# A change to a kernel

A Trainium2 kernel in raw Bass. Each change is traced through the code before it is run; then its result is given, and at the end why.

## The inputs

The reference program's inputs, by name, type and shape:

~~~text
x: float32 [8, 64, 128, 128]
L0_conv_w0: float32 [64, 64, 3, 3]
L0_conv_b0: float32 [64]
L0_conv_w1: float32 [64, 1, 3, 3]
L0_conv_b1: float32 [64]
L0_conv_w2: float32 [1, 1, 3]
L0_conv_b2: float32 [1]
L0_conv_w3: float32 [576, 64, 1, 1]
L0_conv_b3: float32 [576]
L0_conv_wf: float32 [64, 64, 3, 3]
L0_conv_bf: float32 [64]
L1_conv_weights1: float32 [64, 64, 32, 32]
L1_conv_refine_weights1: float32 [64, 64, 32, 32]
L2_conv_alpha: float32 [9]
L2_conv_beta: float32 [1]
L2_conv_kernels: float32 [8, 3, 3]
L3_conv_K: float32 [1, 1, 9, 9]
~~~

## The kernel

This version passes the check below. Parts that the changes do not touch are left out, as marked.

~~~python
from contextlib import ExitStack
import concourse.bass as bass
from concourse import mybir
B, C, H, W = 8, 64, 128, 128
P = 128
G = 32
F = 32
EPS = 1e-5
def layer0_statistics(nc, t):
    F32 = mybir.dt.float32
    ALU = mybir.AluOpType
    ACT = mybir.ActivationFunctionType
    AX = mybir.AxisListType.X
    with ExitStack() as ctx:
        def sb(name, shape, dt=F32):
            return ctx.enter_context(nc.sbuf_tensor(name, shape, dt))
        def sem(name):
            return ctx.enter_context(nc.semaphore(name))
# ... lines 19 to 31 left out
        D = sb("st_d", [P, 3, B])
# ... lines 33 to 51 left out
        const_in = sem("st_const_in")
# ... lines 53 to 64 left out
        block = ctx.enter_context(nc.Block())
        halves = t.x.rearrange("b c (h r) w -> b h c (r w)", h=2)
        @block.sync
        def _(sp):
            for q in range(NCH):
                for h in range(2):
                    sp.dma_start(XC[C * h:C * h + C, q, :], halves[0, h, :, q * CH * W:(q + 1) * CH * W])\
                        .then_inc(chunk_in[q], 16)
            with sp.Fori(1, B) as b:
                for q in range(NCH):
                    sp.wait_ge(chunk_used, b * NCH + (q + 1 - NCH))
                    for h in range(2):
                        sp.dma_start(XC[C * h:C * h + C, q, :], halves[b, h, :, q * CH * W:(q + 1) * CH * W])\
                            .then_inc(chunk_in[q], 16)
# ... lines 79 to 98 left out
        def _(pe):
            pe.wait_ge(chain, C_EX)
            pe.matmul(pg[:, :], grp[:, :], EX[:, :, :].rearrange("p a b -> p (a b)"), start=True, stop=True)\
                .then_inc(group_done, 1)
            pe.wait_ge(chain, C_V)
            for k in range(9):
                last = pe.matmul(pm[:, :], taps[:, k, :], V[:, k, :], start=(k == 0), stop=(k == 8))
            last.then_inc(mean_done, 1)
            pe.wait_ge(xm_done, 1)
            pe.matmul(px[:, :], band[:, :], XM[:, :], start=True, stop=True).then_inc(x2_done, 1)
            pe.wait_ge(x2_out, 2)
            for k in range(9):
                last = pe.matmul(p3[:, k * B:(k + 1) * B], t.w3f[:, k, :], X2[:, :], start=True, stop=True)
            last.then_inc(b3_done, 1)
# ... lines 113 to 192 left out
def wait(eng, sem, value):
    if not isinstance(value, int) or value > 0:
        eng.wait_ge(sem, value)
def layer0_convolutions(nc, t):
# ... lines 197 to 205 left out
    RING = 8
    LO = slice(0, C)
    UP = slice(C, P)
    with ExitStack() as ctx:
        def sb(name, shape, dt=F32):
            return ctx.enter_context(nc.sbuf_tensor(name, shape, dt))
        def sem(name):
            return ctx.enter_context(nc.semaphore(name))
# ... lines 214 to 238 left out
        p3 = [ctx.enter_context(nc.psum_tensor(f"c_p3{s}", [P, SL * W], F32)) for s in range(3)]
        pf = [ctx.enter_context(nc.psum_tensor(f"c_pf{s}", [P, SL * W], F32)) for s in range(2)]
        const_in = sem("c_const_in")
        ws_in = sem("c_ws_in")
        cleared = sem("c_cleared")
# ... lines 244 to 268 left out
        block = ctx.enter_context(nc.Block())
# ... lines 270 to 272 left out
        def at(tile, pairs=SL, off=0):
# ... lines 274 to 504 left out
CT = 4
TILES_C = C // CT
MODES = F // 2 * F
def of_sample(tensor, b):
    if isinstance(b, int):
        return tensor[:, b]
    ap = tensor[:, bass.ds(b, 1)]
    return ap.rearrange("p o a c -> p (o a) c") if len(ap.shape) == 4 else ap.rearrange("p o a -> p (o a)")
class Chain:
    def __init__(self, eng, sem, length, turn):
        self.eng, self.sem, self.base, self.n, self.length = eng, sem, turn * length, 0, length
# ... lines 516 to 551 left out
def forward_rows(pe, psum, x, basis, q):
    for c in range(CT):
        last = pe.matmul(psum[:, c * P:(c + 1) * P], x[:, CT * q + c, :], basis[:, :], start=True, stop=True)
    return last
def forward_columns(pe, psum, T, basis):
    for u in range(F):
        half, u1 = divmod(u, F // 2)
        for k in range(4):
            last = pe.matmul(psum[C * half:C * half + C, u1 * F:(u1 + 1) * F], T[:, k * F + u, :],
                             basis[:, k, :], start=(k == 0), stop=(k == 3))
    return last
def tile_of_T(T, psum, q):
    return (T[:, :, CT * q:CT * q + CT],
            psum[:, :].rearrange("p (c k) -> p k c", c=CT))
class Mixing:
# ... lines 567 to 575 left out
        self.out_done = sem(f"{name}_out_done")
        self.stored = [sem(f"{name}_stored{s}") for s in range(2)]
    def load(self, sp, weights, q):
        s = q % 2
        if q >= 2:
            sp.wait_ge(self.pe_done, 16 * (q - 1))
        for half in range(2):
            x = F // 2 * half + 4 * q
            sp.dma_start(self.wt[s][C * half:C * half + C, :, :],
                         weights[:, :, x:x + 4, :].rearrange("i o x y -> i o (x y)")).then_inc(self.w_in[s], 16)
# ... lines 586 to 605 left out
    def multiply(self, pe, q):
# ... lines 607 to 609 left out
        for n in range(self.QM // self.EIGHT):
# ... lines 611 to 614 left out
            for j in range(self.EIGHT):
                m = n * self.EIGHT + j
                last = pe.matmul(bank[0:2 * B, C * j:C * j + C], self.hd[:, s, m, :], self.wt[s][:, :, m],
                                 start=True, stop=True)
            last.then_inc(self.pe_done, 1)
    def take(self, dve, q, add):
# ... lines 621 to 625 left out
        for n in range(16):
            at = 16 * q + n
            dve.wait_ge(self.pe_done, at + 1)
            bank = self.banks[at % len(self.banks)]
            dst = self.out[s][:, n * 512:(n + 1) * 512]
# ... lines 631 to 635 left out
def layer1_analyse(nc, t):
# ... lines 637 to 639 left out
    with ExitStack() as ctx:
        def sb(name, shape, dt=F32):
            return ctx.enter_context(nc.sbuf_tensor(name, shape, dt))
        def sem(name):
            return ctx.enter_context(nc.semaphore(name))
        def pb(name):
            return ctx.enter_context(nc.psum_tensor(name, [P, 512], F32))
        X = sb("a_x", [P, 2, C, W])
        T = sb("a_t", [P, P, C])
        HM = sb("a_h", [P, B, MODES])
        WT = sb("a_w", [P, 2, C, 128])
        HD = sb("a_hd", [P, 2, 128, 2 * B])
        rows_basis = sb("a_rows", [P, P])
        cols_basis = sb("a_cols", [P, 4, F])
# ... lines 654 to 658 left out
        SC = sb("a_sc", [P, 2, G])
        SCX = sb("a_scx", [1, 2, G, 2])
        SCP = sb("a_scp", [P, 2])
        pT = [pb(f"a_pt{i}") for i in range(4)]
        pH = pb("a_ph")
        pS = ctx.enter_context(nc.psum_tensor("a_ps", [P, 4 * G], F32))
        pP = ctx.enter_context(nc.psum_tensor("a_pp", [P, 2], F32))
        const_in = sem("a_const_in")
        ones_set = sem("a_ones_set")
        cleared = sem("a_cleared")
        x_in = [[sem(f"a_x_in{s}{h}") for h in range(2)] for s in range(2)]
# ... lines 670 to 678 left out
        rows_done = sem("a_rows_done")
        t_out = sem("a_t_out")
        cols_done = sem("a_cols_done")
        h_out = sem("a_h_out")
        mix = Mixing(nc, ctx, sb, sem, "a_mix", HD, [WT[:, s, :, :] for s in range(2)],
                     [X[0:2 * B, s, :, :].rearrange("p c w -> p (c w)") for s in range(2)], pT)
        NT = TILES_C
        LEAD = 4
        SUMS_AT, STD_AT = 9, 11
        block = ctx.enter_context(nc.Block())
        x1 = t.x1.rearrange("b c h w -> b h c w")
        @block.sync
        def _(sp):
            def load(b, s):
                for c in range(0, C, 8):
                    sp.dma_start(X[:, s, c:c + 8, :], x1[b, :, c:c + 8, :]).then_inc(x_in[s][c // 32], 16)
# ... lines 695 to 714 left out
        def _(act):
            def body(b):
                for q in range(NT):
                    act.wait_ge(rows_done, NT * b + (q + 1))
                    if q == 0 and not isinstance(b, int):
                        act.wait_ge(cols_done, b)
                    dst, src = tile_of_T(T, pT[q % 4], q)
                    act.activation(dst, src, ACT.Copy).then_inc(t_out, 1)
                    if q == STD_AT:
                        act.wait_ge(chain, CHAIN * b + CHAIN_VAR)
                        act.activation(st.std[:, :], st.var[:, :], ACT.Sqrt).then_inc(std_done, 1)
                act.wait_ge(scp_done, b + 1)
                if not isinstance(b, int):
                    act.wait_ge(h_out, b)
                act.activation(shift_modes[:, :], ones_modes[:, :], ACT.Copy, scale=SCP[:, 1:2])\
                    .then_inc(shift_done, 1)
            act.nop().then_inc(t_out, 4)
            act.wait_ge(const_in, 48)
            body(0)
            with act.Fori(1, B) as b:
                body(b)
        @block.tensor
        def _(pe):
            def columns(b):
                pe.wait_ge(t_out, NT * b + (NT + 4))
                if not isinstance(b, int):
                    pe.wait_ge(h_out, b)
                forward_columns(pe, pH, T, cols_basis).then_inc(cols_done, 1)
            def body(b, s, before):
                for q in range(NT):
                    if q % 8 == 0:
                        pe.wait_ge(x_in[s][q // 8], 64 * (b // 2) + 64)
# ... lines 747 to 752 left out
                    pe.wait_ge(t_out, NT * b + (q + 1))
                    forward_rows(pe, pT[q % 4], X[:, s, :, :], rows_basis, q).then_inc(rows_done, 1)
                pe.wait_ge(expanded, b + 1)
                for half in range(2):
                    for k in range(2):
                        last = pe.matmul(pP[C * half:C * half + C, k:k + 1],
                                         SCX[:, k, :, :].rearrange("p g e -> p (g e)"), one[:, :],
                                         start=True, stop=True)
                last.then_inc(turned, 1)
            pe.wait_ge(const_in, 48)
# ... lines 763 to 768 left out
            pe.wait_ge(h_out, B - 1)
            columns(B - 1)
            pe.wait_ge(t_out, NT * B + 4)
# ... lines 772 to 774 left out
        def _(dve):
            def modes(b):
                dve.wait_ge(cols_done, b + 1)
                dve.wait_ge(shift_done, b + 1)
                dve.scalar_tensor_tensor(of_sample(HM, b), pH[:, :], SCP[:, 0:1], shift_modes[:, :],
                                         ALU.mult, ALU.add).then_inc(h_out, 1)
                dve.wait_ge(h_out, b + 1)
            def body(b, s, before):
                for g in range(G):
                    if g % 16 == 0:
                        dve.wait_ge(x_in[s][g // 16], 64 * (b // 2) + 64)
                    last = dve.bn_stats(st.bn[:, g, :], X[:, s, 2 * g:2 * g + 2, :].rearrange("p c w -> p (c w)"))
                last.then_inc(bn_done, 1)
# ... lines 788 to 792 left out
                scale, shift = SC[:, 0, :], SC[:, 1, :]
                dve.tensor_copy(scale, st.r[:, :]).then_inc(scale_done, 1)
# ... lines 795 to 797 left out
                for e in range(2):
                    last = dve.tensor_copy(SCX[:, :, :, e], SC[0:1, :, :])
                last.then_inc(expanded, 1)
# ... lines 801 to 806 left out
            dve.memset(HD[:, :, :, :], 0.0).then_inc(cleared, 1)
            dve.wait_ge(cleared, 1)
# ... lines 809 to 814 left out
            for q in range(2):
                mix.spread(dve, HM, q)
            for q in range(mix.CHUNKS):
                mix.take(dve, q, False)
                if q + 2 < mix.CHUNKS:
                    mix.spread(dve, HM, q + 2)
def inverse_columns(pe, psum, O, basis, q):
# ... lines 822 to 840 stand in the diff
        def sem(name):
            return ctx.enter_context(nc.semaphore(name))
# ... lines 843 to 872 stand in the diff
        masked = sem("r_masked")
        rows_done = sem("r_rows_done")
        t_out = sem("r_t_out")
# ... lines 876 to 911 stand in the diff
                mix.load(sp, t.refine1, q)
                mix.store(sp, t.o_sum, q - 2)
                mix.load_old(sp, t.o_ht, q)
            for q in range(mix.CHUNKS - 2, mix.CHUNKS):
                mix.store(sp, t.o_sum, q)
            for s in range(2):
# ... lines 918 to 1023 stand in the diff
                mix.take(dve, q, True)
                if q + 2 < mix.CHUNKS:
                    mix.spread(dve, HM, q + 2)
# ... lines 1027 to 1035 left out
def layers2_and_3(nc, t):
# ... lines 1037 to 1041 left out
    PAD = S3 // 2
    NT = TILES_C
    HALF = NT // 2
    RING = 4
    with ExitStack() as ctx:
        def sb(name, shape, dt=F32):
            return ctx.enter_context(nc.sbuf_tensor(name, shape, dt))
        def sem(name):
            return ctx.enter_context(nc.semaphore(name))
        def pb(name):
            return ctx.enter_context(nc.psum_tensor(name, [P, 512], F32))
# ... lines 1053 to 1058 stand in the diff
        BF = {2: sb("s_b2", [P, S2, P]), 3: sb("s_b3", [P, S3, P])}
        BH = {2: sb("s_bh2", [P, S2, P], F32R), 3: sb("s_bh3", [P, S3, P], F32R)}
# ... lines 1061 to 1064 left out
        stencils = sb("s_stencils", [P, 8, S2 * S2])
        K2 = sb("s_k2", [P, S2 * S2])
# ... lines 1067 to 1072 stand in the diff
        pZ = [pb(f"s_pz{i}") for i in range(2)]
        pA = [pb(f"s_pa{i}") for i in range(2)]
        pC = [pb(f"s_pc{i}") for i in range(3)]
        pS = ctx.enter_context(nc.psum_tensor("s_ps", [P, 4 * G], F32))
        bases_in = sem("s_bases_in")
        const_in = sem("s_const_in")
        cleared = sem("s_cleared")
# ... lines 1080 to 1089 stand in the diff
        chain = {n: sem(f"s_chain{n}") for n in (2, 3)}
        sums_done = {n: sem(f"s_sums_done{n}") for n in (2, 3)}
# ... lines 1092 to 1096 left out
        out_done = sem("s_out_done")
        stored = [[sem(f"s_stored{s}{q}") for q in range(4)] for s in range(2)]
        block = ctx.enter_context(nc.Block())
# ... lines 1100 to 1112 stand in the diff
        def _(sp):
            for dst, src in ((inv_cols[:, :], t.inv_cols), (inv_rows[:, :], t.inv_rows)):
                sp.dma_start(dst, src).then_inc(bases_in, 16)
            sp.wait_ge(cleared, 1)
            load_diagonal(sp, O, t.o_sum, 0, o_in)
            for dst, src in ((shifts[:, :, :], t.shifts), (alpha[:, :], t.alpha),
                             (beta[:, :], t.beta),
                             (stencils[:, :, :].rearrange("p a k -> p (a k)"), t.stencils),
                             (BF[3][:, :, :], t.band3)):
# ... lines 1122 to 1128 stand in the diff
                if here and not (isinstance(b, int) and b == B - 1):
                    sp.wait_ge(icols_done, NT * b + NT)
                    load_diagonal(sp, O, t.o_sum, b + 1, o_in)
                for q in range(4):
                    if before:
                        sp.wait_ge(out_done, NT * (b - 1) + (4 * q + 4))
                        for c in range(16 * q, 16 * q + 16, 8):
                            sp.dma_start(out[b - 1, :, c:c + 8, :], X[:, 1 - s, c:c + 8, :]).then_inc(stored[1 - s][q], 16)
                    if here and not (isinstance(b, int) and b == B - 1):
# ... lines 1138 to 1144 stand in the diff
        def normalised_tiles(act, n, b, s, tiles):
            for q in tiles:
                at, g = NT * b + q, 2 * q
                if q >= 2:
                    act.wait_ge(gl_done[n], NT * b + (q - 1))
                for i in range(2):
                    last = act.activation(GN[n][:, q % 2, 2 * i:2 * i + 2, PAD:PAD + W],
                                          X[:, s, CT * q + 2 * i:CT * q + 2 * i + 2, :], ACT.Identity,
                                          scale=SC[n][:, s, 0, g + i:g + i + 1], bias=SC[n][:, s, 1, g + i:g + i + 1])
                last.then_inc(g_done[n], 1)
                act.wait_ge(g_done[n], 2 * NT * b + (2 * q + 1))
                if q >= RING:
                    act.wait_ge(conv_done[n], NT * b + (q + 1 - RING))
                act.activation(GH[n][:, q % RING, :, :], GN[n][:, q % 2, :, :], ACT.Copy).then_inc(g_done[n], 1)
        @block.scalar
        def _(act):
            def std(n, b):
                act.wait_ge(chain[n], CHAIN * b + CHAIN_VAR)
                act.activation(ST[n].std[:, :], ST[n].var[:, :], ACT.Sqrt).then_inc(std_done[n], 1)
# ... lines 1164 to 1173 stand in the diff
                    normalised_tiles(act, 3, b - 1, 1 - s, range(2, 5))
                if here:
                    std(2, b)
                if before:
                    normalised_tiles(act, 3, b - 1, 1 - s, range(5, HALF + 2))
                if here:
# ... lines 1180 to 1183 left out
                if here:
                    std(3, b)
                if before:
                    normalised_tiles(act, 3, b - 1, 1 - s, range(HALF + 4, NT))
                if here:
                    act.wait_ge(scale_done[3], b + 1)
                    if before:
# ... lines 1191 to 1201 stand in the diff
                for q in tiles:
                    pool.wait_ge(g_done[n], 2 * NT * b + (2 * q + 2))
# ... lines 1204 to 1209 stand in the diff
                    low_parts(2, b, range(NT))
                if before:
# ... lines 1212 to 1221 stand in the diff
                pe.wait_ge(chain[n], CHAIN * b + CHAIN_SUMS)
                pe.matmul(pS[:, :], ones[:, :], ST[n].sums[:, :, :].rearrange("p a g -> p (a g)"), start=True,
                          stop=True).then_inc(sums_done[n], 1)
            def convolve(n, b, tiles, banks, taken):
                size = {2: S2, 3: S3}[n]
                off = PAD - size // 2
                for q in tiles:
                    bank = banks[q % len(banks)]
                    pe.wait_ge(gl_done[n], NT * b + (q + 1))
                    if q >= len(banks):
                        pe.wait_ge(taken, NT * b + (q + 1 - len(banks)))
                    for dx in range(size):
                        for k, (w, g) in enumerate(((BH, GH), (BH, GL), (BL, GH))):
# ... lines 1235 to 1261 stand in the diff
                        pe.wait_ge(b_lo, 2)
                    convolve(2, b, range(NT), pA, x_sum[3])
                if before:
                    convolve(3, b - 1, range(HALF, HALF + 1), pC, out_done)
# ... lines 1266 to 1274 stand in the diff
                x = tile_of(s, q)
                dve.tensor_tensor(x, x, bank[:, :], ALU.add).then_inc(x_sum[n], 1)
            def tile_statistics(n, b, s, q):
                dve.wait_ge(x_sum[n], NT * b + (q + 1))
                for g in (2 * q, 2 * q + 1):
                    last = dve.bn_stats(ST[n].bn[:, g, :], X[:, s, 2 * g:2 * g + 2, :].rearrange("p c w -> p (c w)"))
                if q == NT - 1:
                    last.then_inc(bn_done[n], 1)
            def scales(n, b, s):
                dve.wait_ge(bn_done[n], b + 1)
                step = Chain(dve, chain[n], CHAIN, b)
                group_scale_steps(dve, step, ST[n], sums_done[n], pS, std_done[n], ST[n].std, b)
                dve.tensor_copy(SC[n][:, s, 0, :], ST[n].r[:, :])
                dve.scalar_tensor_tensor(SC[n][:, s, 1, :], ST[n].ms[:, 0:G], -1.0, ST[n].r[:, :], ALU.mult, ALU.mult)\
                    .then_inc(scale_done[n], 1)
                dve.wait_ge(scale_done[n], b + 1)
            def results(b, s, tiles):
                for q in tiles:
                    x = tile_of(s, q)
                    dve.wait_ge(conv_done[3], NT * b + (q + 1))
                    dve.tensor_tensor(x, x, pC[q % 3][:, :], ALU.add).then_inc(out_done, 1)
            def body(b, s, here, before):
# ... lines 1297 to 1304 stand in the diff
                            tile_statistics(2, b, s, q - 1)
                    scales(2, b, s)
                if before:
                    results(b - 1, 1 - s, range(HALF))
                if here:
# ... lines 1310 to 1318 left out
            dve.memset(O[:, :, :], 0.0).then_inc(cleared, 1)
# ... lines 1320 to 1324 left out
            dve.wait_ge(const_in, 16 * 5)
# ... lines 1326 to 1330 left out
            step(dve.tensor_scalar(K2[:, :], stencils[:, 0, :], alpha[:, 0:1], None, ALU.mult))
            for a in range(1, 8):
                step(dve.scalar_tensor_tensor(K2[:, :], stencils[:, a, :], alpha[:, a:a + 1], K2[:, :],
                                              ALU.mult, ALU.add))
            step(dve.tensor_scalar(small[:, 0:1], alpha[:, 8:9], -1.0 / 9.0, None, ALU.mult))
            step(dve.tensor_tensor(small[:, 1:2], alpha[:, 8:9], beta[:, :], ALU.add))
            step(dve.tensor_scalar(K2[:, :], K2[:, :], small[:, 0:1], None, ALU.add))
# ... lines 1338 to 1344 stand in the diff
    for d in range(2):
        for row_in in range(2):
            for row_out in range(2):
                dy = 2 * d + row_in - row_out
                if 0 <= dy < 3:
                    for dx in range(3):
                        blocks[row_in, :, 3 * d + dx, row_out, :] = w[:, :, dy, dx].T
# ... lines 1352 to 1410 left out
def stencil_arrays(alpha, beta, kernels, k3):
    import numpy as np
    flat = {"alpha": alpha, "beta": beta, "stencils": kernels}
# ... lines 1414 to 1429 left out
def conv_stack_kernel(nc, *args):
    F32 = mybir.dt.float32
    t = Arrays(args)
    t.x1 = nc.dram_tensor("x1", (B, C, H, W), F32, kind="Internal").ap()
    t.o_ht = nc.dram_tensor("o_ht", (2 * B, MODES, C), F32, kind="Internal").ap()
    t.o_sum = nc.dram_tensor("o_sum", (2 * B, MODES, C), F32, kind="Internal").ap()
    with ExitStack() as ctx:
        t.gn0 = ctx.enter_context(nc.sbuf_tensor("gn0", [P, 4, B], F32))
        t.b3p = ctx.enter_context(nc.sbuf_tensor("b3p", [P, B, 9], F32))
        t.w3f = ctx.enter_context(nc.sbuf_tensor("w3f", [P, 9, P], F32))
# ... lines 1440 to 1469 left out
~~~

## The check

Each version is built for the chip and then run in the instruction-level simulator with its race detector on. The run must end, and the outputs must be finite and agree with the reference within bounds. A version can fail by a data race, a semaphore race, a deadlock, NaN or inf, wrong values, a read of memory that it has not written, or a refusal by the build. The simulator fills memory that was never written with NaN and refuses most reads of bytes that still belong to an earlier tile.

## Change 1, to the kernel above

~~~diff
--- before.py
+++ after.py
@@ -822,19 +822,31 @@
     for c in range(CT):
         last = pe.matmul(psum[:, c * W:(c + 1) * W], O[:, :, CT * q + c], basis[:, :], start=True, stop=True)
     return last
-def inverse_rows(pe, psum, Z, basis):
-    return pe.matmul(psum[:, :], basis[:, :], Z, start=True, stop=True)
+def inverse_rows(pe, psum, ZH, ZL, basis):
+    pe.matmul(psum[:, :], basis[:, 0, :], ZH, start=True, stop=False)
+    pe.matmul(psum[:, :], basis[:, 0, :], ZL, start=False, stop=False)
+    return pe.matmul(psum[:, :], basis[:, 1, :], ZH, start=False, stop=True)
 def load_diagonal(sp, O, o_ht, b, sem):
     src = o_ht.rearrange("(h b) (u v) o -> b h v u o", h=2, v=F)
     for k in range(4):
         for half in range(2):
             u = F * k + F // 2 * half
             sp.dma_start(O[F * k:F * k + F, u:u + F // 2, :], src[b, half, :, :, :]).then_inc(sem, 16)
+def sample_steps(eng, body):
+    body(0, 0, True, False)
+    with eng.Fori(0, B // 2 - 1) as bb:
+        for u in range(2):
+            body(2 * bb + (1 + u), (1 + u) % 2, True, True)
+    body(B - 1, (B - 1) % 2, True, True)
+    body(B, B % 2, False, True)
 def layer1_refine(nc, t):
     F32 = mybir.dt.float32
+    F32R = mybir.dt.float32r
     ALU = mybir.AluOpType
     ACT = mybir.ActivationFunctionType
     ERR_TH = 0.1
+    ZRING = 4
+    DRING = 4
     with ExitStack() as ctx:
         def sb(name, shape, dt=F32):
             return ctx.enter_context(nc.sbuf_tensor(name, shape, dt))
@@ -843,30 +855,35 @@
         def pb(name):
             return ctx.enter_context(nc.psum_tensor(name, [P, 512], F32))
         X = sb("r_x", [P, 2, C, W])
-        O = sb("r_o", [P, P, C])
+        O = [sb(f"r_o{s}", [P, P, C]) for s in range(2)]
         T = sb("r_t", [P, P, C])
         HM = sb("r_h", [P, B, MODES])
-        WT = sb("r_w", [P, C, 128])
-        HD = sb("r_hd", [P, 2, 128, 2 * B])
-        Z = sb("r_z", [P, 2, CT * W])
-        D = sb("r_d", [P, 3, CT * W])
+        HD = T[:, 0:2 * 128 * 2 * B // C, :].rearrange("p a c -> p (a c)")\
+            .rearrange("p (s m k) -> p s m k", s=2, k=2 * B)
+        ZH = sb("r_zh", [P, ZRING, CT * W], F32R)
+        ZL = sb("r_zl", [P, ZRING, CT * W], F32R)
+        D = sb("r_d", [P, DRING, CT * W])
         SC = sb("r_sc", [P, 2, 2, G])
         rows_basis = sb("r_rows", [P, P])
         cols_basis = sb("r_cols", [P, 4, F])
         inv_cols = sb("r_icols", [P, W])
         inv_rows = sb("r_irows", [P, P])
+        inv_parts = sb("r_iparts", [P, 2, P], F32R)
         pZ = [pb(f"r_pz{i}") for i in range(2)]
         pR = [pb(f"r_pr{i}") for i in range(2)]
-        pT = [pb(f"r_pt{i}") for i in range(3)]
+        pT = [pb(f"r_pt{i}") for i in range(2)]
         pH = pb("r_ph")
-        const_in = sem("r_const_in")
+        inv_in = sem("r_inv_in")
+        fwd_in = sem("r_fwd_in")
         cleared = sem("r_cleared")
-        x_in = [sem(f"r_x_in{s}") for s in range(2)]
-        o_in = sem("r_o_in")
+        x_in = [[sem(f"r_x_in{s}{h}") for h in range(2)] for s in range(2)]
+        o_in = [sem(f"r_o_in{s}") for s in range(2)]
         sc_ready = sem("r_sc_ready")
         norm_done = sem("r_norm_done")
+        basis_split = sem("r_basis_split")
         icols_done = sem("r_icols_done")
-        z_out = sem("r_z_out")
+        zh_out = sem("r_zh_out")
+        zl_out = sem("r_zl_out")
         irows_done = sem("r_irows_done")
         diff_done = sem("r_diff_done")
         abs_done = sem("r_abs_done")
@@ -876,36 +893,53 @@
         cols_done = sem("r_cols_done")
         h_out = sem("r_h_out")
         mix = Mixing(nc, ctx, sb, sem, "r_mix", HD,
-                     [WT, O[:, :, :].rearrange("p a b -> p (a b)").rearrange("p (o m) -> p o m", o=C)],
+                     [o[:, :, :].rearrange("p a b -> p (a b)").rearrange("p (o m) -> p o m", o=C) for o in O],
                      [X[0:2 * B, s, :, :].rearrange("p c w -> p (c w)") for s in range(2)], [*pT, *pR])
         NT = TILES_C
         block = ctx.enter_context(nc.Block())
         x1 = t.x1.rearrange("b c h w -> b h c w")
+        INV, MASK, FWD, TO_T = 2, 3, 5, 6
+        def tile_at(b, s, here, before, q, lag):
+            n = q - lag
+            if n >= 0:
+                return (b, s, n) if here else None
+            return (b - 1, 1 - s, n + NT) if before else None
+        def flat(s, n):
+            return X[:, s, CT * n:CT * n + CT, :].rearrange("p c w -> p (c w)")
         @block.sync
         def _(sp):
-            for dst, src in ((rows_basis[:, :], t.fwd_rows), (cols_basis[:, :, :], t.fwd_cols),
-                             (inv_cols[:, :], t.inv_cols), (inv_rows[:, :], t.inv_rows)):
-                sp.dma_start(dst, src).then_inc(const_in, 16)
             def load(b, s):
                 for c in range(0, C, 8):
-                    sp.dma_start(X[:, s, c:c + 8, :], x1[b, :, c:c + 8, :]).then_inc(x_in[s], 16)
+                    sp.dma_start(X[:, s, c:c + 8, :], x1[b, :, c:c + 8, :]).then_inc(x_in[s][c // 32], 16)
+            for dst, src in ((inv_cols[:, :], t.inv_cols), (inv_rows[:, :], t.inv_rows)):
+                sp.dma_start(dst, src).then_inc(inv_in, 16)
+            sp.wait_ge(cleared, 1)
+            load_diagonal(sp, O[0], t.o_ht, 0, o_in[0])
             load(0, 0)
-            sp.wait_ge(cleared, 1)
-            load_diagonal(sp, O, t.o_ht, 0, o_in)
+            for dst, src in ((rows_basis[:, :], t.fwd_rows), (cols_basis[:, :, :], t.fwd_cols)):
+                sp.dma_start(dst, src).then_inc(fwd_in, 16)
             load(1, 1)
+            sp.wait_ge(cleared, 1 + NT)
+            load_diagonal(sp, O[1], t.o_ht, 1, o_in[1])
+            def next_diagonal(b, s):
+                sp.wait_ge(icols_done, NT * b + NT)
+                load_diagonal(sp, O[s], t.o_ht, b + 2, o_in[s])
+            def next_x(b, s):
+                sp.wait_ge(rows_done, NT * b)
+                load(b + 1, 1 - s)
+            next_diagonal(0, 0)
+            next_x(1, 1)
+            next_diagonal(1, 1)
+            with sp.Fori(1, B // 2 - 1) as bb:
+                for s in range(2):
+                    next_x(2 * bb + s, s)
+                    next_diagonal(2 * bb + s, s)
+            next_x(B - 2, 0)
+            sp.wait_ge(icols_done, NT * (B - 1))
             mix.load(sp, t.refine1, 0)
-            def body(b, s, load_x):
-                sp.wait_ge(icols_done, NT * b + NT)
-                load_diagonal(sp, O, t.o_ht, b + 1, o_in)
-                if load_x:
-                    sp.wait_ge(rows_done, NT * b + NT)
-                    load(b + 2, s)
-            with sp.Fori(0, B // 2 - 1) as bb:
-                for s in range(2):
-                    body(2 * bb + s, s, True)
-            body(B - 2, 0, False)
+            sp.wait_ge(icols_done, NT * B)
+            mix.load(sp, t.refine1, 1)
             sp.wait_ge(rows_done, NT * B)
-            mix.load(sp, t.refine1, 1)
             mix.load_old(sp, t.o_ht, 0)
             mix.load_old(sp, t.o_ht, 1)
             for q in range(2, mix.CHUNKS):
@@ -918,106 +952,100 @@
                 sp.wait_ge(mix.stored[s], 32)
         @block.scalar
         def _(act):
-            def normalise(b, s, q):
-                for g in (2 * q, 2 * q + 1):
-                    last = act.activation(X[:, s, 2 * g:2 * g + 2, :], X[:, s, 2 * g:2 * g + 2, :], ACT.Identity,
-                                          scale=SC[:, s, 0, g:g + 1], bias=SC[:, s, 1, g:g + 1])
-                last.then_inc(norm_done, 1)
-            def body(b, s, more):
-                if more:
-                    act.wait_ge(sc_ready, b + 2)
-                    act.wait_ge(x_in[1 - s], 128 * ((b + 1) // 2) + 128)
-                act.wait_ge(cols_done, b + 1)
-                for q in range(NT + 5):
-                    if q < NT:
+            def body(b, s, here, before):
+                if here:
+                    act.wait_ge(sc_ready, b + 1)
+                for q in range(NT if here else INV):
+                    if here:
                         act.wait_ge(icols_done, NT * b + (q + 1))
-                        if q >= 2:
-                            act.wait_ge(irows_done, NT * b + (q - 1))
-                        act.activation(Z[:, q % 2, :], pZ[q % 2][:, :], ACT.Copy).then_inc(z_out, 1)
-                    if 0 <= q - 2 < NT:
-                        n = q - 2
-                        act.wait_ge(diff_done, NT * b + (n + 1))
-                        act.activation(D[:, n % 3, :], D[:, n % 3, :], ACT.Abs).then_inc(abs_done, 1)
-                    if q < NT and more:
-                        normalise(b + 1, 1 - s, q)
-                    if 0 <= q - 5 < NT:
-                        n = q - 5
-                        act.wait_ge(rows_done, NT * b + (n + 1))
-                        dst, src = tile_of_T(T, pT[n % 3], n)
-                        act.activation(dst, src, ACT.Copy).then_inc(t_out, 1)
-            act.wait_ge(sc_ready, 1)
-            act.wait_ge(x_in[0], 128)
-            for q in range(NT):
-                normalise(0, 0, q)
-            with act.Fori(0, B // 2 - 1) as bb:
-                for s in range(2):
-                    body(2 * bb + s, s, True)
-            body(B - 2, 0, True)
-            body(B - 1, 1, False)
+                        wait(act, irows_done, NT * b + (q + 1 - ZRING))
+                        act.activation(ZH[:, q % ZRING, :], pZ[q % 2][:, :], ACT.Copy).then_inc(zh_out, 1)
+                        if q % 8 == 0:
+                            act.wait_ge(x_in[s][q // 8], 64 * (b // 2) + 64)
+                        for g in (2 * q, 2 * q + 1):
+                            last = act.activation(X[:, s, 2 * g:2 * g + 2, :], X[:, s, 2 * g:2 * g + 2, :], ACT.Identity,
+                                                  scale=SC[:, s, 0, g:g + 1], bias=SC[:, s, 1, g:g + 1])
+                        last.then_inc(norm_done, 1)
+                    if at := tile_at(b, s, here, before, q, INV):
+                        b1, _, n = at
+                        act.wait_ge(diff_done, NT * b1 + (n + 1))
+                        act.activation(D[:, n % DRING, :], D[:, n % DRING, :], ACT.Abs).then_inc(abs_done, 1)
+            act.wait_ge(inv_in, 32)
+            act.activation(inv_parts[:, 0, :], inv_rows[:, :], ACT.Copy).then_inc(basis_split, 1)
+            sample_steps(act, body)
         @block.tensor
         def _(pe):
-            def body(b, s):
-                pe.wait_ge(o_in, 128 * b + 128)
-                for q in range(NT + 4):
-                    if q < NT:
-                        if q >= 2:
-                            pe.wait_ge(z_out, NT * b + (q - 1))
-                        inverse_columns(pe, pZ[q % 2], O, inv_cols, q).then_inc(icols_done, 1)
-                    if 0 <= q - 1 < NT:
-                        n = q - 1
-                        pe.wait_ge(z_out, NT * b + (n + 1))
-                        if n >= 2:
-                            pe.wait_ge(diff_done, NT * b + (n - 1))
-                        inverse_rows(pe, pR[n % 2], Z[:, n % 2, :], inv_rows).then_inc(irows_done, 1)
-                    if 0 <= q - 4 < NT:
-                        n = q - 4
-                        pe.wait_ge(masked, NT * b + (n + 1))
-                        if n >= 3:
-                            pe.wait_ge(t_out, NT * b + (n - 2))
-                        forward_rows(pe, pT[n % 3], X[:, s, :, :], rows_basis, n).then_inc(rows_done, 1)
-                pe.wait_ge(t_out, NT * b + NT)
-                pe.wait_ge(h_out, b + 1)
-                forward_columns(pe, pH, T, cols_basis).then_inc(cols_done, 1)
-            pe.nop().then_inc(cols_done, 1)
-            pe.wait_ge(const_in, 64)
-            with pe.Fori(0, B // 2) as bb:
-                for s in range(2):
-                    body(2 * bb + s, s)
+            def body(b, s, here, before):
+                for q in range(NT if here else FWD + 1):
+                    if here:
+                        if q == 0:
+                            pe.wait_ge(o_in[s], 128 * (b // 2) + 128)
+                        wait(pe, zl_out, NT * b + (q - 1))
+                        inverse_columns(pe, pZ[q % 2], O[s], inv_cols, q).then_inc(icols_done, 1)
+                    if at := tile_at(b, s, here, before, q, INV):
+                        b1, _, n = at
+                        pe.wait_ge(zl_out, NT * b1 + (n + 1))
+                        wait(pe, diff_done, NT * b1 + (n - 1))
+                        inverse_rows(pe, pR[n % 2], ZH[:, n % ZRING, :], ZL[:, n % ZRING, :], inv_parts)\
+                            .then_inc(irows_done, 1)
+                    if q == FWD and before:
+                        pe.wait_ge(t_out, NT * b)
+                        wait(pe, h_out, b - 1)
+                        forward_columns(pe, pH, T, cols_basis).then_inc(cols_done, 1)
+                    if at := tile_at(b, s, here, before, q, FWD):
+                        b1, s1, n = at
+                        if q == FWD and not before:
+                            pe.wait_ge(fwd_in, 32)
+                        pe.wait_ge(masked, NT * b1 + (n + 1))
+                        wait(pe, t_out, NT * b1 + (n - 1))
+                        forward_rows(pe, pT[n % 2], X[:, s1, :, :], rows_basis, n).then_inc(rows_done, 1)
+            pe.wait_ge(basis_split, 2)
+            sample_steps(pe, body)
             for q in range(mix.CHUNKS):
                 mix.multiply(pe, q)
         @block.vector
         def _(dve):
             def scales(b, s):
                 dve.tensor_copy(SC[:, s, :, :], of_sample(t.gn1, b)).then_inc(sc_ready, 1)
-            def body(b, s, more):
-                if more:
-                    scales(b + 1, 1 - s)
-                for q in range(NT + 3):
-                    if q < NT:
-                        dve.wait_ge(norm_done, NT * b + (q + 1))
-                        dve.wait_ge(irows_done, NT * b + (q + 1))
-                        if q >= 3:
-                            dve.wait_ge(masked, NT * b + (q - 2))
-                        dve.tensor_tensor(D[:, q % 3, :], X[:, s, CT * q:CT * q + CT, :].rearrange("p c w -> p (c w)"),
-                                          pR[q % 2][:, :], ALU.subtract).then_inc(diff_done, 1)
-                    if 0 <= q - 2 < NT:
-                        n = q - 2
-                        x = X[:, s, CT * n:CT * n + CT, :].rearrange("p c w -> p (c w)")
-                        dve.wait_ge(abs_done, NT * b + (n + 1))
-                        dve.scalar_tensor_tensor(x, D[:, n % 3, :], ERR_TH, x, ALU.is_gt, ALU.mult).then_inc(masked, 1)
-                dve.wait_ge(cols_done, b + 2)
-                dve.tensor_copy(of_sample(HM, b), pH[:, :]).then_inc(h_out, 1)
-            dve.memset(O[:, :, :], 0.0).then_inc(cleared, 1)
+            def body(b, s, here, before):
+                for q in range(NT if here else TO_T + 1):
+                    if here and q == NT // 2 and not (isinstance(b, int) and b == B - 1):
+                        scales(b + 1, 1 - s)
+                    if q == TO_T and before:
+                        dve.wait_ge(cols_done, b)
+                        dve.tensor_copy(of_sample(HM, b - 1), pH[:, :]).then_inc(h_out, 1)
+                    if at := tile_at(b, s, here, before, q, TO_T):
+                        b1, _, n = at
+                        dve.wait_ge(rows_done, NT * b1 + (n + 1))
+                        dst, src = tile_of_T(T, pT[n % 2], n)
+                        dve.tensor_copy(dst, src).then_inc(t_out, 1)
+                    if at := tile_at(b, s, here, before, q, INV):
+                        b1, s1, n = at
+                        dve.wait_ge(norm_done, NT * b1 + (n + 1))
+                        dve.wait_ge(irows_done, NT * b1 + (n + 1))
+                        wait(dve, masked, NT * b1 + (n + 1 - DRING))
+                        dve.tensor_tensor(D[:, n % DRING, :], flat(s1, n), pR[n % 2][:, :], ALU.subtract)\
+                            .then_inc(diff_done, 1)
+                    if at := tile_at(b, s, here, before, q, MASK):
+                        b1, s1, n = at
+                        dve.wait_ge(abs_done, NT * b1 + (n + 1))
+                        dve.scalar_tensor_tensor(flat(s1, n), D[:, n % DRING, :], ERR_TH, flat(s1, n),
+                                                 ALU.is_gt, ALU.mult).then_inc(masked, 1)
+                    if here:
+                        dve.wait_ge(zh_out, NT * b + (q + 1))
+                        dve.tensor_tensor(ZL[:, q % ZRING, :], pZ[q % 2][:, :], ZH[:, q % ZRING, :], ALU.subtract)\
+                            .then_inc(zl_out, 1)
+                    if not before:
+                        dve.memset(O[1][:, P // NT * q:P // NT * (q + 1), :], 0.0).then_inc(cleared, 1)
+            dve.memset(O[0][:, :, :], 0.0).then_inc(cleared, 1)
             scales(0, 0)
+            dve.wait_ge(basis_split, 1)
+            dve.tensor_tensor(inv_parts[:, 1, :], inv_rows[:, :], inv_parts[:, 0, :], ALU.subtract)\
+                .then_inc(basis_split, 1)
+            sample_steps(dve, body)
             dve.memset(HD[:, :, :, :], 0.0).then_inc(cleared, 1)
-            dve.wait_ge(cleared, 2)
-            dve.nop().then_inc(h_out, 1)
-            with dve.Fori(0, B // 2 - 1) as bb:
-                for s in range(2):
-                    body(2 * bb + s, s, True)
-            body(B - 2, 0, True)
-            body(B - 1, 1, False)
-            dve.wait_ge(h_out, B + 1)
+            dve.wait_ge(cleared, 2 + NT)
+            dve.wait_ge(h_out, B)
             for q in range(2):
                 mix.spread(dve, HM, q)
             for q in range(mix.CHUNKS):
@@ -1053,6 +1081,8 @@
         X = sb("s_x", [P, 2, C, W])
         O = sb("s_o", [P, P, C])
         Z = sb("s_z", [P, 2, CT * W])
+        ZH = sb("s_zh", [P, RING, CT * W], F32R)
+        ZL = sb("s_zl", [P, RING, CT * W], F32R)
         GN = {n: sb(f"s_g{n}", [P, 2, CT, W + 2 * PAD]) for n in (2, 3)}
         GH = {n: sb(f"s_gh{n}", [P, RING, CT, W + 2 * PAD], F32R) for n in (2, 3)}
         GL = {n: sb(f"s_gl{n}", [P, RING, CT, W + 2 * PAD], F32R) for n in (2, 3)}
@@ -1067,6 +1097,7 @@
         small = sb("s_small", [P, 2])
         inv_cols = sb("s_icols", [P, W])
         inv_rows = sb("s_irows", [P, P])
+        inv_parts = sb("s_iparts", [P, 2, P], F32R)
         ones = sb("s_ones", [P, P])
         ST = {n: GroupScaleBuffers(sb, f"s_gs{n}") for n in (2, 3)}
         SC = {n: sb(f"s_sc{n}", [P, 2, 2, G]) for n in (2, 3)}
@@ -1080,10 +1111,13 @@
         built = sem("s_built")
         b_hi = sem("s_b_hi")
         b_lo = sem("s_b_lo")
-        x_in = [[sem(f"s_x_in{s}{q}") for q in range(4)] for s in range(2)]
+        x_in = [[sem(f"s_x_in{s}{h}") for h in range(2)] for s in range(2)]
         o_in = sem("s_o_in")
         icols_done = sem("s_icols_done")
+        basis_split = sem("s_basis_split")
         z_out = sem("s_z_out")
+        zh_out = sem("s_zh_out")
+        zl_out = sem("s_zl_out")
         irows_done = sem("s_irows_done")
         x_sum = {n: sem(f"s_x_sum{n}") for n in (2, 3)}
         bn_done = {n: sem(f"s_bn_done{n}") for n in (2, 3)}
@@ -1100,13 +1134,6 @@
         x1 = t.x1.rearrange("b c h w -> b h c w")
         out = t.out.rearrange("b c h w -> b h c w")
         BUILT = 12 + S2 * S2
-        def steps(eng, body):
-            body(0, 0, True, False)
-            with eng.Fori(0, B // 2 - 1) as bb:
-                for u in range(2):
-                    body(2 * bb + (1 + u), (1 + u) % 2, True, True)
-            body(B - 1, (B - 1) % 2, True, True)
-            body(B, B % 2, False, True)
         def tile_of(s, q):
             return X[:, s, CT * q:CT * q + CT, :].rearrange("p c w -> p (c w)")
         @block.sync
@@ -1122,7 +1149,7 @@
                 sp.dma_start(dst, src).then_inc(const_in, 16)
             def load(b, s, q):
                 for c in range(16 * q, 16 * q + 16, 8):
-                    sp.dma_start(X[:, s, c:c + 8, :], x1[b, :, c:c + 8, :]).then_inc(x_in[s][q], 16)
+                    sp.dma_start(X[:, s, c:c + 8, :], x1[b, :, c:c + 8, :]).then_inc(x_in[s][q // 2], 16)
             for q in range(4):
                 load(0, 0, q)
             def body(b, s, here, before):
@@ -1138,7 +1165,7 @@
                         if before:
                             sp.wait_ge(stored[1 - s][q], 32 * ((b + 1) // 2))
                         load(b + 1, 1 - s, q)
-            steps(sp, body)
+            sample_steps(sp, body)
             for s in range(2):
                 for q in range(4):
                     sp.wait_ge(stored[s][q], 32 * B // 2)
@@ -1164,10 +1191,13 @@
             def body(b, s, here, before):
                 if here:
                     for q in range(NT):
-                        act.wait_ge(icols_done, NT * b + (q + 1))
+                        tile = NT * b + (q + 1)
+                        act.wait_ge(icols_done, tile)
                         if q >= 2:
-                            act.wait_ge(irows_done, NT * b + (q - 1))
+                            act.wait_ge(zl_out, NT * b + (q - 1))
                         act.activation(Z[:, q % 2, :], pZ[q % 2][:, :], ACT.Copy).then_inc(z_out, 1)
+                        act.wait_ge(z_out, tile)
+                        act.activation(ZH[:, q % RING, :], Z[:, q % 2, :], ACT.Copy).then_inc(zh_out, 1)
                 if before:
                     if not here:
                         act.wait_ge(conv_done[3], NT * (b - 1))
@@ -1191,11 +1221,13 @@
                         act.wait_ge(gl_done[3], NT * b)
                         act.wait_ge(conv_done[3], NT * b + (2 - RING))
                     normalised_tiles(act, 3, b, s, range(2))
+            act.wait_ge(bases_in, 32)
+            act.activation(inv_parts[:, 0, :], inv_rows[:, :], ACT.Copy).then_inc(basis_split, 1)
             act.wait_ge(built, BUILT)
             act.wait_ge(const_in, 16 * 5)
             for n in (2, 3):
                 act.activation(BH[n][:, :, :], BF[n][:, :, :], ACT.Copy).then_inc(b_hi, 1)
-            steps(act, body)
+            sample_steps(act, body)
         @block.gpsimd
         def _(pool):
             def low_parts(n, b, tiles):
@@ -1204,6 +1236,11 @@
                     pool.tensor_tensor(GL[n][:, q % RING, :, :], GN[n][:, q % 2, :, :], GH[n][:, q % RING, :, :],
                                        ALU.subtract).then_inc(gl_done[n], 1)
             def body(b, s, here, before):
+                if here:
+                    for q in range(NT):
+                        pool.wait_ge(zh_out, NT * b + (q + 1))
+                        pool.tensor_tensor(ZL[:, q % RING, :], Z[:, q % 2, :], ZH[:, q % RING, :], ALU.subtract)\
+                            .then_inc(zl_out, 1)
                 if before:
                     low_parts(3, b - 1, range(2, HALF + 2))
                 if here:
@@ -1212,10 +1249,13 @@
                     low_parts(3, b - 1, range(HALF + 2, NT))
                 if here:
                     low_parts(3, b, range(2))
+            pool.wait_ge(basis_split, 1)
+            pool.tensor_tensor(inv_parts[:, 1, :], inv_rows[:, :], inv_parts[:, 0, :], ALU.subtract)\
+                .then_inc(basis_split, 1)
             for n in (2, 3):
                 pool.wait_ge(b_hi, n - 1)
                 pool.tensor_tensor(BL[n][:, :, :], BF[n][:, :, :], BH[n][:, :, :], ALU.subtract).then_inc(b_lo, 1)
-            steps(pool, body)
+            sample_steps(pool, body)
         @block.tensor
         def _(pe):
             def sums(n, b):
@@ -1235,27 +1275,34 @@
                             last = pe.matmul(bank[:, :], w[n][:, dx, :], g[n][:, q % RING, :, off + dx:off + dx + W],
                                              start=(dx == 0 and k == 0), stop=(dx == size - 1 and k == 2))
                     last.then_inc(conv_done[n], 1)
+            def inverse_first(b):
+                pe.wait_ge(o_in, 128 * b + 128)
+                for q in range(2):
+                    inverse_columns(pe, pZ[q], O, inv_cols, q).then_inc(icols_done, 1)
+            def inverse(b, n):
+                pe.wait_ge(zl_out, NT * b + (n + 1))
+                if n >= 2:
+                    pe.wait_ge(x_sum[2], NT * b + (n - 1))
+                inverse_rows(pe, pA[n % 2], ZH[:, n % RING, :], ZL[:, n % RING, :], inv_parts).then_inc(irows_done, 1)
             def body(b, s, here, before):
                 if here:
-                    pe.wait_ge(o_in, 128 * b + 128)
-                    for q in range(NT + 1):
+                    for q in range(2, NT + 1):
                         if q < NT:
-                            if q >= 2:
-                                pe.wait_ge(z_out, NT * b + (q - 1))
+                            pe.wait_ge(z_out, NT * b + (q - 1))
                             inverse_columns(pe, pZ[q % 2], O, inv_cols, q).then_inc(icols_done, 1)
-                        if q >= 1:
-                            pe.wait_ge(z_out, NT * b + q)
-                            if q >= 3:
-                                pe.wait_ge(x_sum[2], NT * b + (q - 2))
-                            inverse_rows(pe, pA[(q - 1) % 2], Z[:, (q - 1) % 2, :], inv_rows).then_inc(irows_done, 1)
+                        inverse(b, q - 2)
                 if before:
                     if not here:
                         pe.wait_ge(out_done, NT * (b - 1))
                     convolve(3, b - 1, range(1), pC, out_done)
                 if here:
+                    inverse(b, NT - 1)
+                if before:
+                    convolve(3, b - 1, range(1, 2), pC, out_done)
+                if here:
                     sums(2, b)
                 if before:
-                    convolve(3, b - 1, range(1, HALF), pC, out_done)
+                    convolve(3, b - 1, range(2, HALF), pC, out_done)
                 if here:
                     if not before:
                         pe.wait_ge(b_hi, 2)
@@ -1266,9 +1313,15 @@
                 if here:
                     sums(3, b)
                 if before:
-                    convolve(3, b - 1, range(HALF + 1, NT), pC, out_done)
+                    convolve(3, b - 1, range(HALF + 1, NT - 1), pC, out_done)
+                if here and not (isinstance(b, int) and b == B - 1):
+                    inverse_first(b + 1)
+                if before:
+                    convolve(3, b - 1, range(NT - 1, NT), pC, out_done)
             pe.wait_ge(bases_in, 32)
-            steps(pe, body)
+            pe.wait_ge(basis_split, 2)
+            inverse_first(0)
+            sample_steps(pe, body)
         @block.vector
         def _(dve):
             def tile_sum(n, b, s, q, bank):
@@ -1297,8 +1350,8 @@
                 if here:
                     for q in range(NT + 1):
                         if q < NT:
-                            if q % 4 == 0:
-                                dve.wait_ge(x_in[s][q // 4], 32 * (b // 2) + 32)
+                            if q % 8 == 0:
+                                dve.wait_ge(x_in[s][q // 8], 64 * (b // 2) + 64)
                             dve.wait_ge(irows_done, NT * b + (q + 1))
                             tile_sum(2, b, s, q, pA[q % 2])
                         if q >= 1:
@@ -1338,7 +1391,7 @@
             step(dve.tensor_tensor(K2[:, 4:5], K2[:, 4:5], small[:, 1:2], ALU.add))
             band_matrices(dve, BF[2], shifts, K2, S2, step)
             assert done[0] == BUILT
-            steps(dve, body)
+            sample_steps(dve, body)
 def conv_blocks(w):
     import numpy as np
     blocks = np.zeros((2, C, 6, 2, C), np.float32)
~~~

### Trace

1. The diff in order, without judgement.
- `inverse_rows` becomes three F32R matmuls in one PSUM group. `sample_steps` is hoisted to module level.
- Refine buffers: `O` doubled, `WT` dropped, `HD` a view of `T`, rings `ZH`, `ZL`, `D` of 4, `inv_parts`, `pT` cut to 2 banks.
- Refine semaphores: `inv_in`, `fwd_in`, `x_in[s][h]`, `o_in[s]`, `basis_split`, `zh_out`, `zl_out`.
- Refine queues: SP, ACT, PE and DVE rewritten as a pipeline with lags 2, 3, 5, 6.
- Layers 2/3: `ZH`, `ZL`, `inv_parts`; `x_in` by halves; Pool makes `ZL`; PE moves the first two column tiles to the end of the previous body.

2. Space in refine. Old: X 65536, O 32768, T 32768, HM 16384, WT 32768, HD 16384, Z 4096, D 6144, SC 512, bases 2048, together 209408 bytes. New: X 65536, O 65536, T 32768, HM 16384, ZH+ZL+D 24576, SC 512, bases 2048, inv_parts 1024, together 208384. It shrinks by 1024. PSUM: 2+2+2+1 = 7 banks; layers 2/3 keep 2+2+3+1 = 8.

3. Operand legality. `inv_parts`, `ZH` and `ZL` are all F32R, written by Copy or by a subtraction. Pool in layers 2/3 reads `Z` and `ZH`, both SBUF. In refine the subtraction from `pZ` is on DVE, with one PSUM input. The group starts once and stops once in its bank.

4. Is `inv_parts` written first? ACT waits `inv_in` 32 and copies part 0 (1); DVE waits 1 and writes part 1 (2); PE waits 2. `inv_cols` is covered through the same chain. `fwd_in` 32 is waited at q=5 of body 0, before the first `forward_rows`. In layers 2/3 ACT waits `bases_in` 32 and Pool follows. Closed.

5. SP in refine. `next_diagonal(0,0)` waits icols 16, loads sample 2. `next_x(1,1)` waits rows 16, loads 2 into X slot 0. `next_diagonal(1,1)` loads 3. Trips bb=1,2 load x 3,4,5,6 and diagonals 4,5,6,7; `next_x(6,0)` waits rows 96, loads 7. Every sample arrives once, each in a slot whose last reader is counted. `x_in` gains 4·16 = 64 per half, `o_in[s]` 128 per sample, matching `b // 2`. No later load is issued before the earlier count was consumed.

6. Does `O[1]` get data before zeros? DVE clears 8 rows per q in body 0, 16 pieces; SP waits `cleared` 17. Weights go to `O[0]` after icols 112, when samples 0..6 are read, and to `O[1]` after 128.

7. Rings, tile q of sample b. PE overwrites `pZ[q%2]` after `zl_out` 16b+q-1, so both readers of tile q-2 are done. ACT overwrites `ZH` after irows 16b+q-3, freeing tile q-4; DVE writes `ZL` after that `zh_out`. `pR` waits diff n-1, `pT` waits t_out n-1, `D` waits masked n-3. Each count frees the former owner exactly.

8. Could the lags deadlock? DVE step q needs irows of tile q-2 (PE step q), abs of q-3 (ACT step q-1) and rows of q-6 (PE step q-1). PE step q needs zl and diff from DVE step q-2, masked from DVE step q-2, t_out from step q-1. At q=5 PE waits t_out 16b; DVE copies tile 15 at its q=5, needing only PE's q=4 `forward_rows`. ACT's abs for q-2 waits DVE's diff in step q, which does not wait for that abs. Acyclic. In body 8 ACT runs q=0,1 (tiles 14,15), DVE masks through q=2 and copies to T through q=5, PE does rows through q=4 and columns at q=5.

9. `T` reuse. At q=6 DVE waits cols_done b before copying tile 0 of sample b, so the columns of b-1 have read T. The last `pH` copy waits cols_done 8, then `HD` is cleared over T rows 0..63: 2·128·16 = 4096 = 64·64. `cleared` reaches 1+16+1 = 18 = 2+NT. `pH` is guarded by `h_out` b-1.

10. `SC` slot 1-s is rewritten at q=8 of body b. Its reader was sample b-1 in ACT; DVE has already passed norm_done 16b+6, beyond all of b-1. Closed.

11. Layers 2/3, `ZH[:, q % RING]`: ACT waits icols q+1 and zl q-1, not irows. Can it overwrite tile q-4 unread? PE issues, at iteration q-1, `inverse(b, q-3)`, then columns q. The Trainium skill's TensorE page says MATMULs start and complete in program order, so columns q done implies rows q-3 done, beyond q-4. For q=0,1 `inverse_first(b+1)` follows `inverse(b, 15)`. `Z` is guarded by `zl_out`, ACT's own read by `z_out`.

12. `inverse_first(b+1)` into `pZ` has no z wait, but `inverse(b,15)` waited zl 16b+16. SP loads the next diagonal after icols 16b+16, before its out_done waits, so `o_in` arrives.

13. The removed irows wait and moved convolutions: GH slots 2,3 at tiles 2,3 carry no conv wait. ACT first waits icols 15 of sample b, and PE issued `convolve(3, b-2, NT-1)` before it; TensorE order closes this. `pC[0]` and `pC[1]` before tiles 0,1: PE waited x_sum[2] of b, which DVE issues after the results of b-2. `pA` for n<2 follows `sums(3, b-1)`, whose chain follows every x_sum[3].

14. `x_in` by halves: two quarters × 2 DMAs × 16 = 64, waited at q=0 and 8. `inverse(b,15)` sits before `sums(2,b)`, after tile 0's convolution, whose `gl_done` comes from the previous body. No cycle.

15. Precision: hi·hi + hi·lo + lo·hi drops only lo·lo, so values stay near fp32; a mask flip at 0.1 is possible but small. The riskiest new access is ACT's `ZH` write in layers 2/3, closed by icols_done following the earlier row matmuls on PE. No printed line yields a fault; the forecast is a pass, with residual risk in the hidden `Mixing` lines.

Verdict before the run: it passes the check (chance of passing: 85 in 100).

### Result

The version passed the check.

## Why change 1 passed

A near version was refused by the build:

~~~text
ValueError: I-7473 (InstTensorTensor): ins[0], tensor 'r_pz0', is in PSUM, which the Pool engine (nc.gpsimd) cannot read or write, and the compiler refuses it. Issue this instruction on nc.vector or nc.scalar, or give it a tensor in SBUF
  line 1498, in conv_stack_kernel: layer1_refine(nc, t)
  line 974, in layer1_refine: @block.gpsimd
  line 987, in _: body(b)
  line 979, in body: pool.tensor_tensor(ZL[:, q % ZRING, :], pZ[q % 2][:, :], ZH[:, q % ZRING, :], ALU.subtract)\
~~~

From that version to this one (the hunks that bear on the fault; 9 others are left out):

~~~diff
--- before.py
+++ after.py
@@ -971,19 +971,7 @@
                         act.wait_ge(diff_done, NT * b1 + (n + 1))
                         act.activation(D[:, n % DRING, :], D[:, n % DRING, :], ACT.Abs).then_inc(abs_done, 1)
+            act.wait_ge(inv_in, 32)
+            act.activation(inv_parts[:, 0, :], inv_rows[:, :], ACT.Copy).then_inc(basis_split, 1)
             sample_steps(act, body)
-        @block.gpsimd
-        def _(pool):
-            def body(b):
-                for q in range(NT):
-                    pool.wait_ge(zh_out, NT * b + (q + 1))
-                    pool.tensor_tensor(ZL[:, q % ZRING, :], pZ[q % 2][:, :], ZH[:, q % ZRING, :], ALU.subtract)\
-                        .then_inc(zl_out, 1)
-            pool.wait_ge(inv_in, 32)
-            pool.tensor_copy(inv_parts[:, 0, :], inv_rows[:, :]).then_inc(basis_split, 1)
-            pool.wait_ge(basis_split, 1)
-            pool.tensor_tensor(inv_parts[:, 1, :], inv_rows[:, :], inv_parts[:, 0, :], ALU.subtract)\
-                .then_inc(basis_split, 1)
-            with pool.Fori(0, B) as b:
-                body(b)
         @block.tensor
         def _(pe):
@@ -1044,8 +1032,15 @@
                         dve.scalar_tensor_tensor(flat(s1, n), D[:, n % DRING, :], ERR_TH, flat(s1, n),
                                                  ALU.is_gt, ALU.mult).then_inc(masked, 1)
+                    if here:
+                        dve.wait_ge(zh_out, NT * b + (q + 1))
+                        dve.tensor_tensor(ZL[:, q % ZRING, :], pZ[q % 2][:, :], ZH[:, q % ZRING, :], ALU.subtract)\
+                            .then_inc(zl_out, 1)
                     if not before:
                         dve.memset(O[1][:, P // NT * q:P // NT * (q + 1), :], 0.0).then_inc(cleared, 1)
             dve.memset(O[0][:, :, :], 0.0).then_inc(cleared, 1)
             scales(0, 0)
+            dve.wait_ge(basis_split, 1)
+            dve.tensor_tensor(inv_parts[:, 1, :], inv_rows[:, :], inv_parts[:, 0, :], ALU.subtract)\
+                .then_inc(basis_split, 1)
             sample_steps(dve, body)
             dve.memset(HD[:, :, :, :], 0.0).then_inc(cleared, 1)
@@ -1086,4 +1081,5 @@
         X = sb("s_x", [P, 2, C, W])
         O = sb("s_o", [P, P, C])
+        Z = sb("s_z", [P, 2, CT * W])
         ZH = sb("s_zh", [P, RING, CT * W], F32R)
         ZL = sb("s_zl", [P, RING, CT * W], F32R)
@@ -1195,8 +1192,11 @@
                 if here:
                     for q in range(NT):
-                        act.wait_ge(icols_done, NT * b + (q + 1))
-                        if q >= RING:
-                            act.wait_ge(irows_done, NT * b + (q + 1 - RING))
-                        act.activation(ZH[:, q % RING, :], pZ[q % 2][:, :], ACT.Copy).then_inc(zh_out, 1)
+                        tile = NT * b + (q + 1)
+                        act.wait_ge(icols_done, tile)
+                        if q >= 2:
+                            act.wait_ge(zl_out, NT * b + (q - 1))
+                        act.activation(Z[:, q % 2, :], pZ[q % 2][:, :], ACT.Copy).then_inc(z_out, 1)
+                        act.wait_ge(z_out, tile)
+                        act.activation(ZH[:, q % RING, :], Z[:, q % 2, :], ACT.Copy).then_inc(zh_out, 1)
                 if before:
                     if not here:
@@ -1238,5 +1240,5 @@
                     for q in range(NT):
                         pool.wait_ge(zh_out, NT * b + (q + 1))
-                        pool.tensor_tensor(ZL[:, q % RING, :], pZ[q % 2][:, :], ZH[:, q % RING, :], ALU.subtract)\
+                        pool.tensor_tensor(ZL[:, q % RING, :], Z[:, q % 2, :], ZH[:, q % RING, :], ALU.subtract)\
                             .then_inc(zl_out, 1)
                 if before:
~~~

The easiest place to break was the low half `ZL`, which is `pZ` minus `ZH` while `pZ` is in PSUM. The near version issued that subtraction as `pool.tensor_tensor(ZL[:, q % ZRING, :], pZ[q % 2][:, :], ...)`. The build refused it: "ins[0], tensor 'r_pz0', is in PSUM, which the Pool engine ... cannot read or write". The message states the rule, and the Trainium skill's PSUM page says the same.

In `layer1_refine` this version issues it as `dve.tensor_tensor`, with one PSUM input, after `dve.wait_ge(zh_out, NT * b + (q + 1))`. In `layers2_and_3` the near version had the same Pool read of `pZ`; the build had not reached it. Here ACT copies `pZ` to `Z` in SBUF, and Pool reads only `Z` and `ZH`.

The move must also keep the buffers ordered. In refine, PE refills `pZ` only after `wait(pe, zl_out, NT * b + (q - 1))`, so tile q-2 has been read. In `layers2_and_3`, `act.wait_ge(zl_out, NT * b + (q - 1))` guards `Z` from q = 2. For tiles 0 and 1 the guard is PE order: `inverse_first(b + 1)` follows `inverse(b, NT - 1)`, which waited for `zl_out` 16b + 16. The same order frees `ZH` slots, since `icols_done` for tile q follows the row matmuls of tile q-3.

On a chip. No chip run of this version is shown, and a pass in the simulator leaves that open.

The trace in hindsight. The forecast was right. Step 3 decided the operand question that the near version failed: Pool reads only SBUF, and the `pZ` subtraction in refine is on DVE. Steps 7, 11 and 12 close the slot reuse. The sums of step 2 recount to 209408 and 208384 bytes. Step 2 forms no SBUF total for `layers2_and_3`, where `ZH`, `ZL` and `inv_parts` add 8192 + 8192 + 1024 = 17408 bytes; some allocations there are left out, and the build settles that they fit. The pass also settles, for the simulator's inputs, step 15's doubt about a mask flip at 0.1 and its doubt about the hidden `Mixing` lines.

To carry over. When a subtraction that makes the low half of a split operand is given to an engine, check that every input lies in memory the engine can reach. If a staging copy is added, check which wait frees the copy's slots, also for the first tiles of each sample.
